# A change to a kernel

A Trainium2 kernel in raw Bass for eight cores. Each change is traced through the code before it is run; then its result is given, and at the end why.

## The inputs

From the reference program:

~~~python
kernel_name = 'mk_prb_d1_jaxref_1024_a22f3e'
def setup_inputs(seed: int = 0):
    np.random.seed(seed)
    _w = jnp.asarray
    def _L0_attn_setup():
        import jax, jax.numpy as jnp
        import numpy as np
        B, N, H = (4, 4096, 1024)
        NUM_HEADS = 16
        HEAD_DIM = H // NUM_HEADS
        EPS = 1e-05
        def _layernorm(x, g, b):
            mu = jnp.mean(x, axis=-1, keepdims=True)
            var = jnp.mean(jnp.square(x - mu), axis=-1, keepdims=True)
            return (x - mu) * jax.lax.rsqrt(var + EPS) * g + b
        key = jax.random.key(seed)
        ks = jax.random.split(key, 12)
        s = 0.02
        return {'x': jax.random.normal(ks[0], (B, N, H), dtype=jnp.float32), 'w_qkv': jax.random.normal(ks[1], (3 * H, H), dtype=jnp.float32) * s, 'b_qkv': jax.random.normal(ks[2], (3 * H,), dtype=jnp.float32) * s, 'w_g1': jax.random.normal(ks[3], (HEAD_DIM, H), dtype=jnp.float32) * s, 'b_g1': jax.random.normal(ks[4], (HEAD_DIM,), dtype=jnp.float32) * s, 'w_g2': jax.random.normal(ks[5], (H, HEAD_DIM), dtype=jnp.float32) * s, 'b_g2': jax.random.normal(ks[6], (H,), dtype=jnp.float32) * s, 'w_out': jax.random.normal(ks[7], (H, H), dtype=jnp.float32) * s, 'b_out': jax.random.normal(ks[8], (H,), dtype=jnp.float32) * s, 'ln_g': jnp.ones((H,), dtype=jnp.float32), 'ln_b': jnp.zeros((H,), dtype=jnp.float32)}
    _L0_attn_in = _L0_attn_setup()
    def _L0_ffn_setup():
        import jax, jax.numpy as jnp
        import numpy as np
        B, T, D, E, TOP_K = (4, 4096, 1024, 8, 2)
        CAPACITY_FACTOR = 1.5
        key = jax.random.key(seed)
        k1, k2, k3 = jax.random.split(key, 3)
        x = jax.random.normal(k1, (B, T, D), dtype=jnp.float32)
        Wr = jax.random.normal(k2, (E, D), dtype=jnp.float32) * 0.02
        We = jax.random.normal(k3, (E, D, D), dtype=jnp.float32) * 0.02
        return {'x': x, 'Wr': Wr, 'We': We}
    _L0_ffn_in = _L0_ffn_setup()
    _d = {
        "L0_attn_x": _L0_attn_in["x"],
        "L0_attn_w_qkv": _L0_attn_in["w_qkv"],
        "L0_attn_b_qkv": _L0_attn_in["b_qkv"],
        "L0_attn_w_g1": _L0_attn_in["w_g1"],
        "L0_attn_b_g1": _L0_attn_in["b_g1"],
        "L0_attn_w_g2": _L0_attn_in["w_g2"],
        "L0_attn_b_g2": _L0_attn_in["b_g2"],
        "L0_attn_w_out": _L0_attn_in["w_out"],
        "L0_attn_b_out": _L0_attn_in["b_out"],
        "L0_attn_ln_g": _L0_attn_in["ln_g"],
        "L0_attn_ln_b": _L0_attn_in["ln_b"],
        "L0_ffn_Wr": _L0_ffn_in["Wr"],
        "L0_ffn_We": _L0_ffn_in["We"],
    }
    _x0 = _d["L0_attn_x"]
    _d["L0_attn_x"] = jax.random.normal(jax.random.fold_in(jax.random.key(seed), 1), (8, 2048, 1024), dtype=_x0.dtype)
    del _x0
    return _d
~~~

## The kernel

This version passes the check below.

~~~python
import contextlib
import numpy as np
import concourse.bass as bass
import concourse.mybir as mybir
from concourse.bass_utils import run_bass_kernel_spmd
F32 = mybir.dt.float32
BF16 = mybir.dt.bfloat16
U32 = mybir.dt.uint32
I32 = mybir.dt.int32
AF = mybir.ActivationFunctionType
ALU = mybir.AluOpType
AX = mybir.AxisListType
T = 2048
D = 1024
HC = 8
NT = 16
NB = 4
E = 8
CAP = 769
ET = 7
SE = ET * 128
NSLOT = E * SE
NJE = E * ET
EPS = 1e-5
class Count:
    def __init__(self, sem):
        self.sem = sem
        self.n = 0
    def up(self, k):
        self.n += k
        return (self, self.n)
class Lane:
    def __init__(self, sem):
        self.count = Count(sem)
        self.steps = []
        self.passed = {}
    def after(self, *toks):
        for tok in toks:
            if tok is None:
                continue
            c, v = tok
            if self.passed.get(c, 0) < v:
                self.passed[c] = v
                self.steps.append((None, c, v))
    def run(self, make, *toks, sig=True):
        self.after(*toks)
        if not sig:
            self.steps.append((make, None, 0))
            return None
        self.steps.append((make, self.count, 1))
        return self.count.up(1)
    def move(self, slot, out, in_, *toks):
        self.after(*toks)
        self.steps.append((lambda eng: eng.dma_start(out=out, in_=in_), slot, 16))
        return slot.up(16)
    def play(self, eng):
        for make, c, v in self.steps:
            if make is None:
                eng.wait_ge(c.sem, v)
            elif c is None:
                make(eng)
            else:
                make(eng).then_inc(c.sem, v)
def build_nc():
    nc = bass.Bass("TRN2", target_bir_lowering=False)
    def din(n, s):
        return nc.dram_tensor(n, s, F32, kind="ExternalInput").ap()
    x_tm = din("x_tm", [T, D])
    wq_t = din("wq_t", [D, D])
    wk_t = din("wk_t", [D, D])
    wv_t = din("wv_t", [D, D])
    wo_t = din("wo_t", [D, D])
    wg1_t = din("wg1_t", [D, 64])
    wg2_t = din("wg2_t", [64, D])
    wr_t = din("wr_t", [D, E])
    we = din("we", [E, D, D])
    bq_d = din("bq_d", [128, HC])
    bk_d = din("bk_d", [128, HC])
    bg1_d = din("bg1_d", [64, 1])
    bg2_d = din("bg2_d", [128, HC])
    bv_d = din("bv_d", [128, D])
    bo_d = din("bo_d", [128, D])
    gam_d = din("gam", [128, HC])
    bet_d = din("bet", [128, HC])
    ltri_d = din("ltri", [128, 128])
    ident_d = din("ident", [128, 128])
    y = nc.dram_tensor("y", [T, D], F32, kind="ExternalOutput").ap()
    xn_d = nc.dram_tensor("xn_d", [T, D], BF16, kind="Internal").ap()
    tab_d = nc.dram_tensor("tab_d", [NSLOT + 128, 1], U32, kind="Internal").ap()
    eo_d = nc.dram_tensor("eo_d", [NSLOT + 128, D], BF16, kind="Internal").ap()
    with contextlib.ExitStack() as ctx:
        def sb(n, s, d):
            return ctx.enter_context(nc.sbuf_tensor(n, s, d))
        def counter(n):
            return Count(ctx.enter_context(nc.semaphore(n)))
        xnt = sb("xnt", [128, NT * D], BF16)
        vq = sb("vq", [128, NT * D], BF16)
        stage = sb("stage", [128, NT * D], BF16)
        wring = [sb(f"wr{i}", [128, HC * D], BF16) for i in range(3)]
        wlate = sb("wlate", [128, 2 * HC * D], BF16)
        wsl = [w[:] for w in wring] + [wlate[:, 0:HC * D], wlate[:, HC * D:2 * HC * D]]
        wv3 = [w.rearrange("p (c o) -> p c o", c=HC) for w in wsl]
        xnT = xnt[:].rearrange("p (c t) -> p c t", c=HC)
        zT = xnT
        v_sb = vq[:].rearrange("p (n d) -> p n d", n=NT)
        qT = vq[:].rearrange("p (c t) -> p c t", c=HC)
        def cut(region, at, n, d=BF16):
            k = 2 if d == F32 else 1
            a = region[:, at // 2: at // 2 + n * k]
            return a.bitcast(d) if d != BF16 else a
        KB = 1024
        xf = [cut(wlate, (16 + i * 4) * KB, D, F32) for i in range(4)]
        xhi = [cut(stage, i * 2 * KB, D) for i in range(4)]
        lo = [cut(stage, (8 + i * 2) * KB, D) for i in range(2)]
        xloT = [cut(stage, (12 + i * 2) * KB, D).rearrange("p (c k) -> p c k", c=HC)
                for i in range(2)]
        xnf = [cut(stage, (16 + i * 4) * KB, D, F32) for i in range(2)]
        xg = [cut(stage, i * 2 * KB, D) for i in range(4)]
        xgT = [cut(stage, (8 + i * 2) * KB, D).rearrange("p (c k) -> p c k", c=HC)
               for i in range(3)]
        eo = [cut(stage, (14 + i * 2) * KB, D) for i in range(3)]
        n_sb = [cut(stage, (20 + i * 2) * KB, D) for i in range(4)]
        gate = [cut(stage, (28 + i) * KB, 512) for i in range(2)]
        t1 = [cut(stage, (30 + i) * KB, 512) for i in range(2)]
        xb = [cut(vq, i * 4 * KB, D, F32) for i in range(5)]
        g0 = [cut(vq, (20 + i * 2) * KB, D) for i in range(2)]
        g1 = [cut(vq, (24 + i * 2) * KB, D) for i in range(2)]
        bo_sb = cut(vq, 28 * KB, D, F32)
        bv_sb = sb("bv_sb", [128, D], F32)
        gh = sb("gh", [64, T], BF16)
        wg1_sb = sb("wg1_sb", [128, HC, 64], BF16)
        wg2_sb = sb("wg2_sb", [64, D], BF16)
        wr_f = sb("wr_f", [128, HC, E], F32)
        wr_hl = sb("wr_hl", [128, HC, 2 * E], BF16)
        ident = sb("ident_sb", [128, 128], BF16)
        ltri = sb("ltri_sb", [128, 128], BF16)
        ones = sb("ones", [128, 128], BF16)
        bq_sb = sb("bq_sb", [128, HC], F32)
        bk_sb = sb("bk_sb", [128, HC], F32)
        bg1_sb = sb("bg1_sb", [64, 1], F32)
        bg2_sb = sb("bg2_sb", [128, HC], F32)
        gam_sb = sb("gam_sb", [128, HC], F32)
        bet_sb = sb("bet_sb", [128, HC], F32)
        eps_sb = sb("eps_sb", [128, 1], F32)
        half_sb = sb("half_sb", [128, 1], F32)
        bst = sb("bst", [128, 2, 2, 6], F32)
        mv = sb("mv", [128, 2, 2], F32)
        sd = sb("sd", [128, 2], F32)
        rs = sb("rs", [128, 2], F32)
        nmr = sb("nmr", [128, 2], F32)
        eT = [sb(f"eT{i}", [128, 512], BF16) for i in range(3)]
        e_sb = [sb(f"e_sb{i}", [128, 512], BF16) for i in range(2)]
        kv_sb = sb("kv_sb", [128, HC, 128], BF16)
        kacc = sb("kacc", [128, 128], F32)
        nm = sb("nm", [128, 32], F32)
        nb = sb("nb", [128, 32], F32)
        zs = sb("zs", [128, 32], F32)
        mn = sb("mn", [128, HC], F32)
        sbs = sb("sbs", [128, 32], F32)
        zw = sb("zw", [128, 4], F32)
        zt = sb("zt", [128, 1], F32)
        rz = sb("rz", [128, 1], F32)
        sr = sb("sr", [128, 4], F32)
        lr2 = sb("lr2", [128, NT, 2 * E], F32)
        lg = sb("lg", [128, NT, E], F32)
        mx = sb("mx", [128, NT, 8], F32)
        mi = sb("mi", [128, NT, 8], U32)
        ef = sb("ef", [128, 2, NT], F32)
        io_i = sb("io_i", [128, E], I32)
        io_f = sb("io_f", [128, E], F32)
        oh = sb("oh", [128, 2, NT * E], F32)
        hb = sb("hb", [128, NT * E], BF16)
        dd = sb("dd", [128, NT], F32)
        ex = sb("ex", [128, NT], F32)
        wt = sb("wt", [128, 2, NT], F32)
        ctmp = sb("ctmp", [128, 2, NT * E], F32)
        cpos = sb("cpos", [128, NT * E], F32)
        pos = sb("pos", [128, 2, NT], F32)
        over = sb("over", [128, 2, NT], F32)
        slot_f = sb("slot_f", [128, 2, NT], F32)
        away = sb("away", [128, 2, NT], F32)
        slot = sb("slot", [128, 2 * NT], U32)
        pz_i = sb("pz_i", [128, 2], I32)
        pz_f = sb("pz_f", [128, 2], F32)
        tid = sb("tid", [128, NT], I32)
        pos_i = sb("pos_i", [128, 2 * NT], I32)
        prow = sb("prow", [128, 2 * NT], I32)
        pcol = sb("pcol", [128, 2 * NT], I32)
        trow_f = sb("trow_f", [128, 2, NT], F32)
        tcol_f = sb("tcol_f", [128, 2, NT], F32)
        trow = sb("trow", [128, 2 * NT], U32)
        tabs = sb("tabs", [128, NJE], U32)
        tz = sb("tz", [128, NJE + 1], U32)
        with nc.psum_tensor("PS", [128, 4096], F32) as PS:
            bank = [PS[:, 512 * b: 512 * (b + 1)] for b in range(8)]
            bankh = [b.bitcast(BF16) for b in bank]
            btok = [None] * 8
            PE = Lane(ctx.enter_context(nc.semaphore("s_pe")))
            DV = Lane(ctx.enter_context(nc.semaphore("s_dv")))
            AC = Lane(ctx.enter_context(nc.semaphore("s_ac")))
            GP = Lane(ctx.enter_context(nc.semaphore("s_gp")))
            SP = Lane(ctx.enter_context(nc.semaphore("s_sp")))
            def mm(out, l, r, start, stop, *toks, sig=False):
                return PE.run(lambda e: e.matmul(out, l, r, start=start, stop=stop),
                              *toks, sig=sig)
            def tr(out, in_, *toks, sig=False):
                return PE.run(lambda e: e.transpose(out, in_, ident[:]), *toks, sig=sig)
            def act(out, in_, func, *toks, bias=0.0, scale=1.0, acc=None):
                if acc is None:
                    return AC.run(lambda e: e.activation(out, in_, func, bias=bias, scale=scale),
                                  *toks)
                return AC.run(lambda e: e.activation(out, in_, func, bias=bias, scale=scale,
                                                     accum_out=acc), *toks)
            def tcopy(lane, out, in_, *toks):
                if lane is AC:
                    return AC.run(lambda e: e.copy(out, in_), *toks)
                return lane.run(lambda e: e.tensor_copy(out, in_), *toks)
            def tt(lane, out, a, b, op, *toks):
                return lane.run(lambda e: e.tensor_tensor(out, a, b, op), *toks)
            def ts(lane, out, a, s1, op0, s2, op1, *toks):
                if op1 is None:
                    return lane.run(lambda e: e.tensor_scalar(out, a, s1, None, op0=op0), *toks)
                return lane.run(lambda e: e.tensor_scalar(out, a, s1, s2, op0=op0, op1=op1),
                                *toks)
            def stt(lane, out, a, s, b, op0, op1, *toks):
                return lane.run(lambda e: e.scalar_tensor_tensor(out, a, s, b, op0=op0, op1=op1),
                                *toks)
            def mset(lane, out, v, *toks):
                return lane.run(lambda e: e.memset(out, v), *toks)
            c_small = counter("c_small")
            c_smal2 = counter("c_smal2")
            c_x = [counter(f"c_x{i}") for i in range(4)]
            c_w = [counter(f"c_w{i}") for i in range(5)]
            c_wb = counter("c_wb")
            c_xd = [counter(f"c_xd{i}") for i in range(4)]
            def load_x(t, *toks):
                return SP.move(c_x[t % 4], xf[t % 4], x_tm[128 * t:128 * (t + 1), :], *toks)
            x_tok = {t: load_x(t) for t in range(4)}
            for dst, src in ((wr_f[:], wr_t.rearrange("(c p) e -> p c e", p=128)),
                             (bk_sb[:], bk_d), (bq_sb[:], bq_d), (bg1_sb[:], bg1_d),
                             (bg2_sb[:], bg2_d), (gam_sb[:], gam_d), (bet_sb[:], bet_d),
                             (bv_sb[:], bv_d)):
                t_small = AC.move(c_small, dst, src)
            mset(DV, eps_sb[:], EPS)
            mset(DV, half_sb[:], -0.5)
            mset(DV, ones[:], 1.0)
            t_const = mset(DV, kv_sb[:], 0.0)
            t_zero = AC.move(counter("c_zero"), eo_d[NSLOT:NSLOT + 128, :],
                             kv_sb[:].rearrange("p c k -> p (c k)"), t_const)
            GP.move(c_smal2, ident[:], ident_d)
            GP.move(c_smal2, ltri[:], ltri_d)
            tk = {}
            t_sm2 = GP.move(c_smal2, wr_hl[:, :, 0:E], wr_t.rearrange("(c p) e -> p c e", p=128))
            def w_half(slot, src, h, *toks):
                return GP.move(c_w[slot] if h == 0 else c_wb, wv3[slot][:, :, 512 * h:512 * (h + 1)],
                               src.rearrange("(c p) o -> p c o", p=128)[:, :, 512 * h:512 * (h + 1)],
                               *toks)
            def w_load(slot, src, *toks):
                return GP.move(c_w[slot], wv3[slot], src.rearrange("(c p) o -> p c o", p=128), *toks)
            t_wv = [w_half(0, wv_t, 0), w_half(0, wv_t, 1)]
            GP.run(lambda e: e.iota(io_i[:], [[1, E]], base=0, channel_multiplier=0))
            GP.run(lambda e: e.iota(pz_i[:], [[0, 2]], base=NSLOT, channel_multiplier=1))
            t_iota = GP.run(lambda e: e.iota(tid[:], [[128, NT]], base=0, channel_multiplier=1))
            t_tz = mset(GP, tz[:], 0)
            tk["tab0"] = SP.move(counter("c_tz"), tab_d.rearrange("(p j) o -> p (j o)", p=128),
                                 tz[:], t_tz)
            t_wk = w_load(1, wk_t)
            c_wg = counter("c_wg")
            GP.move(c_wg, wg1_sb[:], wg1_t.rearrange("(c p) o -> p c o", p=128))
            t_wg = GP.move(c_wg, wg2_sb[:], wg2_t)
            t_wq = w_load(2, wq_t)
            t_wrlo = tt(DV, wr_hl[:, :, E:2 * E], wr_f[:], wr_hl[:, :, 0:E], ALU.subtract,
                        t_small, t_sm2)
            tcopy(DV, io_f[:], io_i[:], t_iota)
            t_iof = tcopy(DV, pz_f[:], pz_i[:])
            stat = {}
            xnf_tok = {}
            hi_tok = {}
            lo_tok = {}
            evh = {}
            evl = {}
            trl = {}
            trh = {}
            xd_tok = {}
            rt = {}
            v_tok = {}
            def h_stats(t):
                s = t % 2
                b0 = DV.run(lambda e: e.bn_stats(bst[:, s, 0, :], xf[t % 4][:, 0:512]),
                            x_tok[t], stat.get(t - 2))
                b1 = DV.run(lambda e: e.bn_stats(bst[:, s, 1, :], xf[t % 4][:, 512:1024]))
                m = DV.run(lambda e: e.bn_aggr(mv[:, s, :], bst[:, s, :, :].rearrange(
                    "p a b -> p (a b)")), b1)
                q = act(sd[:, s:s + 1], mv[:, s, 1:2], AF.Sqrt, m, t_const,
                        bias=eps_sb[:, 0:1])
                r = DV.run(lambda e: e.reciprocal(rs[:, s:s + 1], sd[:, s:s + 1]), q)
                n = ts(DV, nmr[:, s:s + 1], mv[:, s, 0:1], rs[:, s:s + 1], ALU.mult,
                       -1.0, ALU.mult, r)
                xnf_tok[t] = act(xnf[s], xf[t % 4], AF.Identity, n, lo_tok.get(t - 2),
                                 bias=nmr[:, s:s + 1], scale=rs[:, s:s + 1])
                stat[t] = xnf_tok[t]
                if t + 4 < NT:
                    x_tok[t + 4] = load_x(t + 4, xnf_tok[t])
            def h_hi(t):
                hi_tok[t] = tcopy(DV, xhi[t % 4], xnf[t % 2], xnf_tok[t], trh.get(t - 4),
                                  lo_tok.get(t - 4), xd_tok.get(t - 4))
                lo_tok[t] = tt(GP, lo[t % 2], xnf[t % 2], xhi[t % 4], ALU.subtract,
                               hi_tok[t], trl.get(t - 2))
                xd_tok[t] = SP.move(c_xd[t % 4], xn_d[128 * t:128 * (t + 1), :], xhi[t % 4],
                                    hi_tok[t])
            def h_trans(t, src, b, dst, tok, after):
                for c in range(HC):
                    p = tr(bankh[b][:, 128 * c:128 * (c + 1)], src[:, 128 * c:128 * (c + 1)],
                           tok, btok[b], t_sm2, sig=(c == HC - 1))
                btok[b] = tcopy(DV, dst, bankh[b].rearrange("p (c k) -> p c k", c=HC), p, after)
                return p, btok[b]
            def h_v(t):
                for h in range(2):
                    b = 3 + 2 * (t % 2) + h
                    for c in range(HC):
                        p = mm(bank[b], xnT[:, c, 128 * t:128 * (t + 1)],
                               wv3[0][:, c, 512 * h:512 * (h + 1)], c == 0, c == HC - 1,
                               t_wv[h], evh[t], btok[b], sig=(c == HC - 1))
                    v_tok[t] = btok[b] = tcopy(AC, v_sb[:, t, 512 * h:512 * (h + 1)], bank[b], p)
            def h_router(t):
                lgt = bank[7][:, 16 * t:16 * (t + 1)]
                for c in range(HC):
                    mm(lgt, xnT[:, c, 128 * t:128 * (t + 1)], wr_hl[:, c, :], c == 0, False,
                       t_wrlo)
                for c in range(HC):
                    rt[t] = mm(lgt[:, 0:E], xloT[t % 2][:, c, :], wr_hl[:, c, 0:E], False,
                               c == HC - 1, evl[t], sig=(c == HC - 1))
            h_stats(0)
            for s in range(NT + 1):
                if s + 1 < NT:
                    h_stats(s + 1)
                if s < NT:
                    h_hi(s)
                if s >= 1:
                    trl[s - 1], evl[s - 1] = h_trans(s - 1, lo[(s - 1) % 2], 2, xloT[(s - 1) % 2],
                                                     lo_tok[s - 1], rt.get(s - 3))
                    h_v(s - 1)
                if s < NT:
                    trh[s], evh[s] = h_trans(s, xhi[s % 4], s % 2, xnT[:, :, 128 * s:128 * (s + 1)],
                                        hi_tok[s], None)
                if s >= 1:
                    h_router(s - 1)
            t_xnT = evh[NT - 1]
            t_head_pe = rt[NT - 1]
            t_head_lo = evl[NT - 1]
            route = []
            def piece(f):
                route.append(f)
            def r_logits():
                a = tcopy(DV, lr2[:].rearrange("p n e -> p (n e)"), bank[7][:, 0:256], rt[NT - 1])
                btok[7] = a
                tk["lg"] = tt(DV, lg[:], lr2[:, :, 0:E], lr2[:, :, E:2 * E], ALU.add, a)
            piece(r_logits)
            def r_top(lo_t, hi_t):
                def f():
                    for t in range(lo_t, hi_t):
                        tk["mx"] = DV.run(lambda e, t=t: e.max(mx[:, t, :], lg[:, t, :]), tk["lg"])
                    for t in range(lo_t, hi_t):
                        tk["mi"] = DV.run(lambda e, t=t: e.max_index(mi[:, t, :], mx[:, t, :],
                                                                     lg[:, t, :]), tk["mx"])
                return f
            for q in range(4):
                piece(r_top(4 * q, 4 * q + 4))
            def r_onehot():
                for k in range(2):
                    a = tcopy(DV, ef[:, k, :], mi[:, :, k], tk["mi"])
                    tk["oh"] = tt(DV, oh[:, k, :].rearrange("p (n e) -> p n e", e=E),
                                  ef[:, k, :].rearrange("p (n o) -> p n o", o=1).broadcast_to(
                                      [128, NT, E]),
                                  io_f[:].rearrange("p (o e) -> p o e", o=1).broadcast_to(
                                      [128, NT, E]), ALU.is_equal, a, t_iof)
                tk["hb"] = tt(DV, hb[:], oh[:, 0, :], oh[:, 1, :], ALU.add, tk["oh"])
                tk["dd"] = tt(DV, dd[:], mx[:, :, 1], mx[:, :, 0], ALU.subtract)
            piece(r_onehot)
            def r_count():
                mm(bank[7][:, 0:128], ltri[:], hb[:], True, False, tk["hb"], btok[7], t_const)
                for s in range(1, NT):
                    p = mm(bank[7][:, 8 * s:128], ones[:], hb[:, 0:128 - 8 * s], False, s == NT - 1,
                           sig=(s == NT - 1))
                e = act(ex[:], dd[:], AF.Exp, tk["dd"])
                btok[7] = tk["cp"] = tcopy(DV, cpos[:], bank[7][:, 0:128], p)
                a = ts(DV, wt[:, 0, :], ex[:], 1.0, ALU.add, None, None, e)
                a = DV.run(lambda e: e.reciprocal(wt[:, 0, :], wt[:, 0, :]), a)
                tk["wt"] = tt(DV, wt[:, 1, :], ex[:], wt[:, 0, :], ALU.mult, a)
            piece(r_count)
            def away_to(of, c, b):
                d = ts(DV, away[:], of[:], -1.0, ALU.mult, pz_f[:, 0:1], ALU.add, c, t_iof)
                d = tt(DV, away[:], away[:], over[:], ALU.mult, d, b)
                tk["aw"] = tt(DV, of[:], of[:], away[:], ALU.add, d)
                return of[:]
            def r_table():
                p3 = "p k n -> p (k n)"
                a = tcopy(DV, pos_i[:], pos[:].rearrange(p3), tk["pos"])
                b = DV.run(lambda e: e.tensor_single_scalar(pcol[:], pos_i[:], 7,
                                                            ALU.arith_shift_right), a)
                a = DV.run(lambda e: e.tensor_single_scalar(prow[:], pos_i[:], 127,
                                                            ALU.bitwise_and), a)
                a = tcopy(DV, trow_f[:].rearrange(p3), prow[:], a)
                b = tcopy(DV, tcol_f[:].rearrange(p3), pcol[:], b)
                b = stt(DV, tcol_f[:], ef[:], float(ET), tcol_f[:], ALU.mult, ALU.add, b)
                a = stt(DV, trow_f[:], trow_f[:], float(NJE), tcol_f[:], ALU.mult, ALU.add, a, b)
                tk["ti"] = tcopy(DV, trow[:], away_to(trow_f, a, tk["ov"]).rearrange(p3), tk["aw"])
            def r_slots():
                for k in range(2):
                    tk["ct"] = tt(DV, ctmp[:, k, :], oh[:, k, :], cpos[:], ALU.mult, tk["cp"])
                a = DV.run(lambda e: e.reduce_sum(
                    pos[:].rearrange("p k n -> p (k n)"),
                    ctmp[:].rearrange("p k (n e) -> p (k n) e", e=E), axis=AX.X), tk["ct"])
                tk["pos"] = a
                b = tk["ov"] = ts(DV, over[:], pos[:], float(CAP), ALU.is_ge, None, None, a)
                c = stt(DV, slot_f[:], ef[:], float(SE), pos[:], ALU.mult, ALU.add)
                tk["si"] = tcopy(DV, slot[:], away_to(slot_f, c, b).rearrange("p k n -> p (k n)"),
                                 tk["aw"])
            piece(r_slots)
            c_sc = counter("c_sc")
            def r_scatter():
                t_tab0 = tk["tab0"]
                for t in range(NT):
                    for k in range(2):
                        GP.after(tk["ti"], t_tab0)
                        col = k * NT + t
                        GP.steps.append((lambda e, t=t, col=col: e.indirect_dma_start(
                            out=tab_d, out_offset=bass.IndirectOffsetOnAxis(
                                ap=trow[:, col:col + 1], axis=0),
                            in_=tid[:, t:t + 1].bitcast(U32), in_offset=None), c_sc, 16))
                        tk["sc"] = c_sc.up(16)
                tk["tab"] = SP.move(counter("c_tab"), tabs[:],
                                    tab_d[0:NSLOT, :].rearrange("(p j) o -> p (j o)", p=128),
                                    tk["sc"])
            piece(r_table)
            piece(r_scatter)
            t_v = v_tok[NT - 1]
            NJ = HC * NB
            nb_tok = {}
            ex_tok = {}
            et_tok = {}
            kv_pe = {}
            kf_tok = {}
            for b in range(8):
                pass
            def k_proj(j):
                ch, b = j // NB, j % NB
                bk = j % 3
                for c in range(HC):
                    p = mm(bank[bk], wv3[1][:, c, 128 * ch:128 * (ch + 1)],
                           xnT[:, c, 512 * b:512 * (b + 1)], c == 0, c == HC - 1,
                           t_wk, t_xnT, btok[bk], sig=(c == HC - 1))
                a = DV.run(lambda e: e.tensor_reduce(nm[:, j:j + 1], bank[bk], AX.X, ALU.max,
                                                     negate=True), p)
                nb_tok[j] = ts(DV, nb[:, j:j + 1], nm[:, j:j + 1], bk_sb[:, ch:ch + 1],
                               ALU.subtract, bk_sb[:, ch:ch + 1], ALU.add, a, t_small)
                ex_tok[j] = act(eT[j % 3][:], bank[bk], AF.Exp, nb_tok[j], kv_tr.get(j - 3),
                                bias=nb[:, j:j + 1], acc=zs[:, j:j + 1])
                btok[bk] = ex_tok[j]
            kv_tr = {}
            def k_trans(j):
                bk = 3 + j % 2
                for i in range(4):
                    p = tr(bankh[bk][:, 128 * i:128 * (i + 1)], eT[j % 3][:, 128 * i:128 * (i + 1)],
                           ex_tok[j], btok[bk], sig=(i == 3))
                kv_tr[j] = p
                et_tok[j] = btok[bk] = tcopy(DV, e_sb[j % 2][:], bankh[bk][:, 0:512], p,
                                             kv_pe.get(j - 2))
            def k_kv(j):
                ch, b = j // NB, j % NB
                bk = 5 + ch % 2
                for i in range(4):
                    p = mm(bank[bk][:, 128 * b:128 * (b + 1)], e_sb[j % 2][:, 128 * i:128 * (i + 1)],
                           v_sb[:, 4 * b + i, 128 * ch:128 * (ch + 1)], i == 0, i == 3,
                           et_tok[j], t_v, btok[bk] if b == 0 else None, sig=(i == 3))
                kv_pe[j] = p
                if b == NB - 1:
                    k_final(ch, bk, p)
            def k_final(ch, bk, p):
                q = slice(NB * ch, NB * ch + NB)
                a = DV.run(lambda e: e.tensor_reduce(mn[:, ch:ch + 1], nm[:, q], AX.X, ALU.min),
                           kf_tok.get(ch - 1))
                s = act(sbs[:, q], nm[:, q], AF.Exp, a, bias=mn[:, ch:ch + 1], scale=-1.0)
                a = tt(DV, zw[:], sbs[:, q], zs[:, q], ALU.mult, s)
                a = DV.run(lambda e: e.reduce_sum(zt[:], zw[:], axis=AX.X), a)
                a = DV.run(lambda e: e.reciprocal(rz[:], zt[:]), a)
                a = ts(DV, sr[:], sbs[:, q], rz[:, 0:1], ALU.mult, None, None, a)
                a = ts(DV, kacc[:], bank[bk][:, 0:128], sr[:, 0:1], ALU.mult, None, None, a, p)
                for b in range(1, NB):
                    a = stt(DV, kacc[:], bank[bk][:, 128 * b:128 * (b + 1)], sr[:, b:b + 1],
                            kacc[:], ALU.mult, ALU.add, a)
                btok[bk] = a
                for h in range(2):
                    r = slice(64 * h, 64 * h + 64)
                    kf_tok[ch] = tt(DV, kv_sb[r, ch, r], kacc[r, r],
                                    bv_sb[r, 128 * ch + 64 * h:128 * ch + 64 * h + 64], ALU.add,
                                    a, t_zero, t_small)
            for j in range(NJ + 3):
                if j < NJ:
                    k_proj(j)
                if 2 <= j < NJ + 2:
                    k_trans(j - 2)
                if j >= 3:
                    k_kv(j - 3)
                if route and j >= 1:
                    route.pop(0)()
            t_kv = kf_tok[HC - 1]
            q_tok = {}
            for j in range(NJ):
                oc, b = j // NB, j % NB
                bk = j % 4
                for c in range(HC):
                    p = mm(bank[bk], wv3[2][:, c, 128 * oc:128 * (oc + 1)],
                           xnT[:, c, 512 * b:512 * (b + 1)], c == 0, c == HC - 1,
                           t_wq, btok[bk], sig=(c == HC - 1))
                q_tok[j] = btok[bk] = act(qT[:, oc, 512 * b:512 * (b + 1)], bank[bk], AF.Silu, p,
                                          bias=bq_sb[:, oc:oc + 1])
            t_q = q_tok[NJ - 1]
            g_tok = {}
            for b in range(NB):
                bk = 4 + b % 2
                for c in range(HC):
                    p = mm(bank[bk][0:64, :], wg1_sb[:, c, :], xnT[:, c, 512 * b:512 * (b + 1)],
                           c == 0, c == HC - 1, t_wg, btok[bk], sig=(c == HC - 1))
                g_tok[b] = btok[bk] = ts(DV, gh[:, 512 * b:512 * (b + 1)], bank[bk][0:64, :],
                                         bg1_sb[:, 0:1], ALU.add, None, None, p, t_small)
            t_xn_free = p
            t_we = {}
            we_free = {}
            def load_we(e, slot, *toks):
                t_we[e] = w_load(slot, we[e:e + 1, :, :].rearrange("e a b -> (e a) b"), *toks)
            wslot = {}
            order = [3, 4, 0, 1, 2]
            for e in range(E):
                wslot[e] = order[e % 5]
            load_we(0, 3)
            load_we(1, 4, stat[NT - 1])
            load_we(2, 0, v_tok[NT - 1])
            load_we(3, 1, kv_pe[NJ - 1])
            load_we(4, 2, t_xn_free)
            n_tok = {}
            ntr = {}
            at_stat = {}
            z_tok = None
            gi = 0
            zsig = {}
            zmul = {}
            def a_out(t):
                b, i, s = t // 4, t % 4, t % 2
                for h in range(2):
                    bk = 2 * s + h
                    for c in range(4):
                        ch = 4 * h + c
                        p = mm(bank[bk][:, 128 * c:128 * (c + 1)], qT[:, ch, 128 * t:128 * (t + 1)],
                               kv_sb[:, ch, :], True, True, t_q, t_kv, btok[bk], sig=(c == 3))
                    m = DV.run(lambda e, h=h, bk=bk: e.bn_stats(bst[:, s, h, :], bank[bk]), p)
                m = DV.run(lambda e: e.bn_aggr(mv[:, s, :], bst[:, s, :, :].rearrange(
                    "p a b -> p (a b)")), m, at_stat.get(t - 2))
                a = ts(DV, sd[:, s:s + 1], mv[:, s, 1:2], EPS, ALU.add, None, None, m)
                r = tt(GP, rs[:, s:s + 1], sd[:, s:s + 1], half_sb[:], ALU.pow, a)
                n = ts(DV, nmr[:, s:s + 1], mv[:, s, 0:1], rs[:, s:s + 1], ALU.mult,
                       -1.0, ALU.mult, r)
                n_tok[t] = act(n_sb[i], PS[:, 1024 * s:1024 * (s + 1)], AF.Identity, n,
                               ntr.get(b - 1), lo_tok[NT - 1], t_head_pe, bias=nmr[:, s:s + 1], scale=rs[:, s:s + 1])
                at_stat[t] = n_tok[t]
                btok[2 * s] = btok[2 * s + 1] = n_tok[t]
                return p
            for b in range(NB):
                for i in range(4):
                    t_qfree = a_out(4 * b + i)
                for c in range(HC):
                    bk = 4 + gi % 2
                    g2 = gi % 2
                    p = mm(bank[bk], wg2_sb[0:64, 128 * c:128 * (c + 1)],
                           gh[:, 512 * b:512 * (b + 1)], True, True, g_tok[NB - 1], btok[bk],
                           sig=True)
                    zsig[gi] = btok[bk] = act(gate[g2], bank[bk], AF.Sigmoid, p, zmul.get(gi - 2),
                                              bias=bg2_sb[:, c:c + 1])
                    bk = 6 + gi % 2
                    for i in range(4):
                        p = tr(bankh[bk][:, 128 * i:128 * (i + 1)], n_sb[i][:, 128 * c:128 * (c + 1)],
                               n_tok[4 * b + i], btok[bk], sig=(i == 3))
                    ntr[b] = p
                    btok[bk] = ts(DV, t1[g2], bankh[bk][:, 0:512], gam_sb[:, c:c + 1], ALU.mult,
                                  bet_sb[:, c:c + 1], ALU.add, p, zmul.get(gi - 2))
                    zmul[gi] = tt(DV, zT[:, c, 512 * b:512 * (b + 1)], t1[g2], gate[g2], ALU.mult,
                                  btok[bk], zsig[gi], t_xn_free)
                    gi += 1
            t_z = zmul[gi - 1]
            c_xg = [counter(f"c_xg{i}") for i in range(4)]
            c_eo = [counter(f"c_eo{i}") for i in range(3)]
            xg_tok = {}
            xtr = {}
            xgt_tok = {}
            mo_pe = {}
            eo_tok = {}
            st_tok = {}
            def row0(j):
                return (j // ET) * SE + (j % ET) * 128
            def m_load(j):
                GP.after(tk["tab"], xtr.get(j - 4), *[xd_tok[t] for t in range(NT - 4, NT)])
                GP.steps.append((lambda e: e.indirect_dma_start(
                    out=xg[j % 4], out_offset=None, in_=xn_d,
                    in_offset=bass.IndirectOffsetOnAxis(ap=tabs[:, j:j + 1], axis=0)),
                    c_xg[j % 4], 16))
                xg_tok[j] = c_xg[j % 4].up(16)
            def m_trans(j):
                bk = j % 2
                for c in range(HC):
                    p = tr(bankh[bk][:, 128 * c:128 * (c + 1)], xg[j % 4][:, 128 * c:128 * (c + 1)],
                           xg_tok[j], btok[bk], sig=(c == HC - 1))
                xtr[j] = p
                xgt_tok[j] = btok[bk] = tcopy(AC, xgT[j % 3],
                                              bankh[bk].rearrange("p (c k) -> p c k", c=HC), p,
                                              mo_pe.get(j - 3))
            def m_out(j):
                e = j // ET
                for h in range(2):
                    bk = 2 + 2 * (j % 3) + h
                    for c in range(HC):
                        p = mm(bank[bk], xgT[j % 3][:, c, :],
                               wv3[wslot[e]][:, c, 512 * h:512 * (h + 1)], c == 0, c == HC - 1,
                               t_we[e], xgt_tok[j], btok[bk], sig=(c == HC - 1))
                    lane = DV if h == 0 else AC
                    eo_tok[(j, h)] = btok[bk] = tcopy(lane, eo[j % 3][:, 512 * h:512 * (h + 1)],
                                                      bank[bk], p, st_tok.get(j - 3))
                mo_pe[j] = p
                st_tok[j] = SP.move(c_eo[j % 3], eo_d[row0(j):row0(j) + 128, :], eo[j % 3],
                                    eo_tok[(j, 0)], eo_tok[(j, 1)])
                if j % ET == ET - 1:
                    if e + 5 < E:
                        load_we(e + 5, wslot[e], p)
                    elif e + 5 == E:
                        tk["wo_slot"] = wslot[e]
                        tk["wo"] = w_load(wslot[e], wo_t, p)
            for j in range(4):
                m_load(j)
            m_trans(0)
            for j in range(NJE):
                if j + 1 < NJE:
                    m_trans(j + 1)
                if j + 4 < NJE:
                    m_load(j + 4)
                m_out(j)
            t_st = [st_tok[NJE - 1], st_tok[NJE - 2], st_tok[NJE - 3]]
            c_xb = [counter(f"c_xb{i}") for i in range(5)]
            c_g0 = [counter(f"c_g0{i}") for i in range(2)]
            c_g1 = [counter(f"c_g1{i}") for i in range(2)]
            c_y = [counter(f"c_y{i}") for i in range(5)]
            t_bo = SP.move(counter("c_bo"), bo_sb, bo_d, t_qfree)
            xb_tok = {}
            xo_tok = {}
            ga = {}
            gb = {}
            r1 = {}
            y_tok = {}
            fin = {}
            def gather(done, dst, col, *toks):
                GP.after(*toks)
                GP.steps.append((lambda e: e.indirect_dma_start(
                    out=dst, out_offset=None, in_=eo_d,
                    in_offset=bass.IndirectOffsetOnAxis(ap=slot[:, col:col + 1], axis=0)),
                    done, 16))
                return done.up(16)
            def o_fetch(t):
                xb_tok[t] = SP.move(c_xb[t % 5], xb[t % 5], x_tm[128 * t:128 * (t + 1), :],
                                    t_qfree, y_tok.get(t - 5))
                ga[t] = gather(c_g0[t % 2], g0[t % 2], t, t_qfree, tk["si"], t_zero, *t_st,
                               r1.get((t - 2, 0)))
                gb[t] = gather(c_g1[t % 2], g1[t % 2], NT + t, r1.get((t - 2, 1)))
                xo_tok[t] = tt(GP, xb[t % 5], xb[t % 5], bo_sb, ALU.add, xb_tok[t], t_bo)
            def o_sum(t):
                a = stt(DV, xb[t % 5], g0[t % 2], wt[:, 0, t:t + 1], xb[t % 5], ALU.mult, ALU.add,
                        ga[t], xo_tok[t], tk["wt"])
                r1[(t, 0)] = a
                r1[(t, 1)] = stt(DV, xb[t % 5], g1[t % 2], wt[:, 1, t:t + 1], xb[t % 5], ALU.mult,
                                 ALU.add, gb[t], a)
            o_fetch(0)
            o_fetch(1)
            for t in range(NT):
                o_sum(t)
                if t + 2 < NT:
                    o_fetch(t + 2)
                s = t % 4
                for h in range(2):
                    bk = 2 * s + h
                    for c in range(HC):
                        p = mm(bank[bk], zT[:, c, 128 * t:128 * (t + 1)],
                               wv3[tk["wo_slot"]][:, c, 512 * h:512 * (h + 1)], c == 0, c == HC - 1,
                               tk["wo"], t_z, btok[bk], sig=(c == HC - 1))
                a = tt(DV, xb[t % 5], PS[:, 1024 * s:1024 * (s + 1)], xb[t % 5], ALU.add,
                       p, r1[(t, 1)])
                btok[2 * s] = btok[2 * s + 1] = a
                y_tok[t] = AC.move(c_y[t % 5], y[128 * t:128 * (t + 1), :], xb[t % 5], a)
            for t in range(NT - 5, NT):
                AC.after(y_tok[t])
            with nc.Block() as block:
                @block.tensor
                def _(eng):
                    PE.play(eng)
                @block.vector
                def _(eng):
                    DV.play(eng)
                @block.scalar
                def _(eng):
                    AC.play(eng)
                @block.sync
                def _(eng):
                    SP.play(eng)
                @block.gpsimd
                def _(eng):
                    GP.play(eng)
    return nc
_NC_CACHE = None
def kernel(L0_attn_x, L0_attn_w_qkv, L0_attn_b_qkv, L0_attn_w_g1, L0_attn_b_g1,
           L0_attn_w_g2, L0_attn_b_g2, L0_attn_w_out, L0_attn_b_out, L0_attn_ln_g,
           L0_attn_ln_b, L0_ffn_Wr, L0_ffn_We):
    global _NC_CACHE
    def f(a):
        return np.asarray(a, np.float32)
    def tr(a):
        return np.ascontiguousarray(f(a).T)
    def cols(a):
        return np.ascontiguousarray(f(a).reshape(HC, 128).T)
    def rows(a):
        return np.ascontiguousarray(np.broadcast_to(f(a)[None, :], (128, D)))
    x = f(L0_attn_x)
    w_qkv = f(L0_attn_w_qkv)
    b_qkv = f(L0_attn_b_qkv)
    shared = {
        "wq_t": tr(w_qkv[0:D]),
        "wk_t": tr(w_qkv[D:2 * D]),
        "wv_t": tr(w_qkv[2 * D:3 * D]),
        "wg1_t": tr(L0_attn_w_g1),
        "wg2_t": tr(L0_attn_w_g2),
        "wo_t": tr(L0_attn_w_out),
        "wr_t": tr(L0_ffn_Wr),
        "we": np.ascontiguousarray(f(L0_ffn_We)),
        "bq_d": cols(b_qkv[0:D]),
        "bk_d": cols(b_qkv[D:2 * D]),
        "bv_d": rows(b_qkv[2 * D:3 * D]),
        "bg1_d": np.ascontiguousarray(f(L0_attn_b_g1)[:, None]),
        "bg2_d": cols(L0_attn_b_g2),
        "bo_d": rows(L0_attn_b_out),
        "gam": cols(L0_attn_ln_g),
        "bet": cols(L0_attn_ln_b),
        "ltri": np.triu(np.ones((128, 128), np.float32), 1),
        "ident": np.eye(128, dtype=np.float32),
    }
    in_maps = []
    for b in range(8):
        m = dict(shared)
        m["x_tm"] = np.ascontiguousarray(x[b])
        in_maps.append(m)
    if _NC_CACHE is None:
        _NC_CACHE = build_nc()
    res = run_bass_kernel_spmd(_NC_CACHE, in_maps, core_ids=list(range(8)))
    return np.stack([np.asarray(r["y"], np.float32) for r in res.results], axis=0)
~~~

## The check

Each version is built for the chip and then run in the instruction-level simulator with its race detector on. The run must end, and the outputs must be finite and agree with the reference within bounds. A version can fail by a data race, a semaphore race, a deadlock, NaN or inf, wrong values, a read of memory that it has not written, or a refusal by the build. The simulator fills memory that was never written with NaN and refuses most reads of bytes that still belong to an earlier tile.

## Change 1, to the kernel above

~~~diff
--- before.py
+++ after.py
@@ -53,10 +53,33 @@
         self.after(*toks)
         self.steps.append((lambda eng: eng.dma_start(out=out, in_=in_), slot, 16))
         return slot.up(16)
-    def play(self, eng):
+    @contextlib.contextmanager
+    def when(self, key, floor):
+        outer, known, at = self.steps, dict(self.passed), {}
+        self.steps = []
+        yield
         for make, c, v in self.steps:
+            if make is not None and c is not None:
+                at[c] = at.get(c, 0) + v
+        skip = [(c, c.n - k, k) for c, k in at.items()]
+        outer.append((("when", key, floor, self.steps, skip), None, 0))
+        self.steps = outer
+        self.passed = known
+    def play(self, eng, steps=None, vals=None):
+        for make, c, v in (self.steps if steps is None else steps):
             if make is None:
                 eng.wait_ge(c.sem, v)
+            elif isinstance(make, tuple) and make[0] == "read":
+                vals = [eng.value_load(make[1][0:1, k:k + 1]) for k in range(E)]
+            elif isinstance(make, tuple):
+                _, key, floor, body, skip = make
+                with eng.If(vals[key] > floor):
+                    self.play(eng, body, vals)
+                with eng.Else():
+                    for d, base, k in skip:
+                        if base > 0:
+                            eng.wait_ge(d.sem, base)
+                        eng.sem_inc(d.sem, k)
             elif c is None:
                 make(eng)
             else:
@@ -115,6 +138,7 @@
         xloT = [cut(stage, (12 + i * 2) * KB, D).rearrange("p (c k) -> p c k", c=HC)
                 for i in range(2)]
         xnf = [cut(stage, (16 + i * 4) * KB, D, F32) for i in range(2)]
+        nil = cut(stage, 30 * KB, D)
         xg = [cut(stage, i * 2 * KB, D) for i in range(4)]
         xgT = [cut(stage, (8 + i * 2) * KB, D).rearrange("p (c k) -> p c k", c=HC)
                for i in range(3)]
@@ -191,6 +215,7 @@
         trow = sb("trow", [128, 2 * NT], U32)
         tabs = sb("tabs", [128, NJE], U32)
         tz = sb("tz", [128, NJE + 1], U32)
+        cnt_i = sb("cnt_i", [128, E], I32)
         with nc.psum_tensor("PS", [128, 4096], F32) as PS:
             bank = [PS[:, 512 * b: 512 * (b + 1)] for b in range(8)]
             bankh = [b.bitcast(BF16) for b in bank]
@@ -262,6 +287,7 @@
             GP.run(lambda e: e.iota(pz_i[:], [[0, 2]], base=NSLOT, channel_multiplier=1))
             t_iota = GP.run(lambda e: e.iota(tid[:], [[128, NT]], base=0, channel_multiplier=1))
             t_tz = mset(GP, tz[:], 0)
+            t_nil = mset(GP, nil, 0.0)
             tk["tab0"] = SP.move(counter("c_tz"), tab_d.rearrange("(p j) o -> p (j o)", p=128),
                                  tz[:], t_tz)
             t_wk = w_load(1, wk_t)
@@ -383,7 +409,11 @@
                     p = mm(bank[7][:, 8 * s:128], ones[:], hb[:, 0:128 - 8 * s], False, s == NT - 1,
                            sig=(s == NT - 1))
                 e = act(ex[:], dd[:], AF.Exp, tk["dd"])
-                btok[7] = tk["cp"] = tcopy(DV, cpos[:], bank[7][:, 0:128], p)
+                for s in range(NT):
+                    q = mm(bank[7][:, 128:128 + E], ones[:], hb[:, 8 * s:8 * s + 8], s == 0,
+                           s == NT - 1, sig=(s == NT - 1))
+                tk["cp"] = tcopy(DV, cpos[:], bank[7][:, 0:128], p, q)
+                btok[7] = tk["cnt"] = tcopy(DV, cnt_i[:], bank[7][:, 128:128 + E], q)
                 a = ts(DV, wt[:, 0, :], ex[:], 1.0, ALU.add, None, None, e)
                 a = DV.run(lambda e: e.reciprocal(wt[:, 0, :], wt[:, 0, :]), a)
                 tk["wt"] = tt(DV, wt[:, 1, :], ex[:], wt[:, 0, :], ALU.mult, a)
@@ -434,6 +464,12 @@
                                     tk["sc"])
             piece(r_table)
             piece(r_scatter)
+            c_ez = counter("c_ez")
+            for e in range(E):
+                tk["ez"] = SP.move(
+                    c_ez, eo_d[e * SE + 512:(e + 1) * SE, :].rearrange("(k p) d -> p k d", p=128),
+                    nil.rearrange("p (o d) -> p o d", o=1).broadcast_to([128, ET - 4, D]),
+                    t_nil, stat[NT - 1])
             t_v = v_tok[NT - 1]
             NJ = HC * NB
             nb_tok = {}
@@ -538,6 +574,8 @@
             load_we(2, 0, v_tok[NT - 1])
             load_we(3, 1, kv_pe[NJ - 1])
             load_we(4, 2, t_xn_free)
+            DV.after(tk["ez"])
+            SP.after(tk["ez"])
             n_tok = {}
             ntr = {}
             at_stat = {}
@@ -597,14 +635,41 @@
             st_tok = {}
             def row0(j):
                 return (j // ET) * SE + (j % ET) * 128
+            lanes = (PE, DV, AC, SP)
+            for lane in lanes:
+                lane.after(tk["cnt"])
+                lane.steps.append((("read", cnt_i), None, 0))
+            SURE = 4
+            @contextlib.contextmanager
+            def tile(j, *on):
+                with contextlib.ExitStack() as st:
+                    if j % ET >= SURE:
+                        for lane in on:
+                            st.enter_context(lane.when(j // ET, 128 * (j % ET)))
+                    yield
             def m_load(j):
-                GP.after(tk["tab"], xtr.get(j - 4), *[xd_tok[t] for t in range(NT - 4, NT)])
+                m_load_now(j)
+            def m_trans(j):
+                with tile(j, PE, AC):
+                    m_trans_now(j)
+            def m_out(j):
+                with tile(j, PE, DV, AC, SP):
+                    p = m_out_now(j)
+                e = j // ET
+                if j % ET == ET - 1:
+                    if e + 5 < E:
+                        load_we(e + 5, wslot[e], p)
+                    elif e + 5 == E:
+                        tk["wo_slot"] = wslot[e]
+                        tk["wo"] = w_load(wslot[e], wo_t, p)
+            def m_load_now(j):
+                GP.after(tk["tab"], xg_tok.get(j - 4), xtr.get(j - 4), *[xd_tok[t] for t in range(NT - 4, NT)])
                 GP.steps.append((lambda e: e.indirect_dma_start(
                     out=xg[j % 4], out_offset=None, in_=xn_d,
                     in_offset=bass.IndirectOffsetOnAxis(ap=tabs[:, j:j + 1], axis=0)),
                     c_xg[j % 4], 16))
                 xg_tok[j] = c_xg[j % 4].up(16)
-            def m_trans(j):
+            def m_trans_now(j):
                 bk = j % 2
                 for c in range(HC):
                     p = tr(bankh[bk][:, 128 * c:128 * (c + 1)], xg[j % 4][:, 128 * c:128 * (c + 1)],
@@ -613,7 +678,7 @@
                 xgt_tok[j] = btok[bk] = tcopy(AC, xgT[j % 3],
                                               bankh[bk].rearrange("p (c k) -> p c k", c=HC), p,
                                               mo_pe.get(j - 3))
-            def m_out(j):
+            def m_out_now(j):
                 e = j // ET
                 for h in range(2):
                     bk = 2 + 2 * (j % 3) + h
@@ -627,12 +692,7 @@
                 mo_pe[j] = p
                 st_tok[j] = SP.move(c_eo[j % 3], eo_d[row0(j):row0(j) + 128, :], eo[j % 3],
                                     eo_tok[(j, 0)], eo_tok[(j, 1)])
-                if j % ET == ET - 1:
-                    if e + 5 < E:
-                        load_we(e + 5, wslot[e], p)
-                    elif e + 5 == E:
-                        tk["wo_slot"] = wslot[e]
-                        tk["wo"] = w_load(wslot[e], wo_t, p)
+                return p
             for j in range(4):
                 m_load(j)
             m_trans(0)
~~~

### Trace

**Step 1: the hunks in order.**
- `Lane.when` and `play`: one lane's steps become a conditional body with an Else that waits and increments; `play` gains "read" and "when" entries.
- `nil`: bytes 30–32 KB of `stage`.
- `cnt_i`: [128, 8] int32, 32 bytes per partition.
- `t_nil`: GP memset of `nil`.
- `r_count`: 16 more matmuls into `bank[7][:, 128:136]`, then a copy to `cnt_i`.
- `c_ez`: eight SP DMAs of zeros into `eo_d`.
- `DV.after(tk["ez"])` and `SP.after(tk["ez"])` before the z phase.
- Four lanes read `cnt_i`; `tile` guards tiles with `j % ET >= 4`.
- `m_load` also waits for `xg_tok.get(j-4)`; the weight loads move out of the guarded body.

**Step 2: space.** The large regions take 180224 bytes. `bv_sb`, `gh`, `wg1_sb` and `wg2_sb` bring 191488. Router weights, the three matrices, biases and statistics bring 193076. `eT`, `e_sb` and `kv_sb` bring 200244. `kacc` through `sr` bring 201340. Routing tensors up to `cpos` bring 207164, and the rest up to `tz` 209104. With `cnt_i` the sum is 209136, against about 208 KiB. Margin: about 3,700 bytes, more than small alignment gaps plausibly need.

**Step 3: is the count right?** `hb` is tile-major, eight experts per tile, so `hb[:, 8*s:8*s+8]` is tile s. `ones` as stationary operand sums partitions, so every row of columns 128:136 holds expert totals. The first matmul has start=True, which in bank 7 clears written-bits over the whole bank. Could that spoil the prefix counts in columns 0:128? The Trainium skill's PSUM page says `first_mm` clears bits and not data, and that group's last matmul, `s == NT - 1`, is issued earlier. Nothing accumulates there afterwards, so its data stands.

The copy to `cpos` waits for `p, q`, so DVE does not read bank 7 while the new matmuls write it. `cnt_i` follows and becomes `btok[7]`. The integers reach at most 2048, exact in fp32.

**Step 4: `nil` and its DMAs.** The memset writes 30–32 KB. Head users of `stage` are `xhi` 0–8, `lo` 8–12, `xloT` 12–16 and `xnf` 16–24, so none overlap. The next user is `t1`, at 30 and 31 KB, written by DV. Could `t1` overwrite the source while a DMA reads it? `DV.after(tk["ez"])` waits for c_ez ≥ 128, all eight increments of 16, a full count that no partial set can reach.

Shapes: rows `e*896+512` to `(e+1)*896` are 384 = 3·128, viewed as [128, 3, 1024]; the source broadcasts to [128, 3, 1024] in bf16. The source repeats and no destination element does. These DMAs write the same rows that later stores write; `SP.after(tk["ez"])` precedes those stores. The zero rows NSLOT onward are untouched. Their waits, `t_nil` and `stat[NT-1]`, come from GP and AC work that needs nothing later on SP, so no cycle forms.

**Step 5: the guard.** Tile 4 of an expert holds rows 512–639 and runs if count > 512; tile 6 runs if count > 768. Slot positions kept are 0..768 since `over` is `>= 769`. A count of 769 or more has slot 768 in tile 6, and 769 > 768 holds. A count of 512 uses rows 0–511, tiles 0–3, all unconditional. Overflow goes to the NSLOT rows. Hence no gathered row belongs to a skipped tile.

All lanes read the same `cnt_i`, each after `lane.after(tk["cnt"])`. `r_count` is the seventh route piece, popped at j=7 of the k loop, so the token exists. `vals` is set in the outer `play` and handed to the recursive call.

**Step 6: semaphores on a skip, first trip j=4.** `m_trans(4)` contains one PE signal and one AC signal; `m_out(4)` two PE, one DV, one AC, and 16 on `c_eo[1]`. At exit `skip` is `(c, c.n - k, k)`. The Else waits for the lane's own earlier signals, then adds k. For `c_eo[1]` the only earlier store is j=1, so base is 16, then SP adds 16 to reach 32; the guarded move would also reach 32. Could the early increment fill in for an unfinished DMA? `eng.wait_ge(d.sem, base)` precedes it, so the full earlier count has arrived.

For PE, base covers the last signalled matmul, and matmuls complete in program order, so the whole earlier PE work is complete.

**Step 7: waits hidden in a skipped body.** A wait in a body must not count as done later. `known = dict(self.passed)` is taken at entry and restored at exit, so later steps repeat it. Does anything need ordering that ran only through the skipped tile?
- `xg`: the load of j+4 formerly relied on PE having waited for load j. When PE skips, `xtr[j]` says nothing of that DMA. The added `xg_tok.get(j - 4)` on GP covers the write-after-write; for j=8 it waits for c_xg[0] ≥ 32.
- `xgT[j % 3]`: AC waits for `mo_pe.get(j-3)`, whose skipped value implies all earlier PE reads.
- Banks 0 and 1 are always drained by AC; banks 2+2r by DV, 3+2r by AC. The drain lane per bank is fixed, so a skipped token still implies the previous drain.
- `eo[j % 3]`: DV and AC wait for `st_tok.get(j-3)`, which is the c_eo value of step 6.
- Weights: `load_we(e+5, wslot[e], p)` waits for the PE value at tile 6, reached after every PE read of the slot, run or skipped.

**Step 8: middle and last trips.** At j=27 (expert 3, tile 6) every lane may skip while GP still loads; its table entries are real tokens or 0, in bounds. At j=55, `c_eo[1]` is completed by either path. `t_st` takes the final values of all three counters. SP raises them only after `SP.after(tk["ez"])` and GP waits for these full counts, so the GP gathers are ordered behind zeros and stores alike. Loads 52–55 may go unread; nothing reuses 0–8 KB afterwards.

**Step 9: deadlock.** Each Else waits only for its own lane's or its own DMA's past. GP has no guarded part, and in the tile loop its waits are for PE values and DMA counts that both branches supply. Since all four lanes compare the same integer, no lane runs a body whose partner skips it.

**Step 10: builder calls.** `eng.value_load`, `eng.If(vals[key] > floor)`, `eng.Else()` and `eng.sem_inc` are unseen, and the Trainium skill does not say how they build. `cnt_i` is in SBUF, which every engine reads. This residual doubt is the main one.

**Step 11: weighing.** No fault was found. The riskiest new access is the `xg` reload after an unread load, closed by `xg_tok.get(j - 4)`; next are the early increments, closed by `eng.wait_ge(d.sem, base)`. The forecast is a pass, with some doubt kept for the conditional calls.

Verdict before the run: it passes the check (chance of passing: 83 in 100).

### Result

The version passed the check. It also gave the right result on a Trainium2 chip.

## Why change 1 passed

A near version failed with a data race:

~~~text
PsumBankConflict: PSUM bank conflict (core 0): DVE READ(PS) and the earlier PE WRITE(PS) both use PSUM bank 7, partitions 0-31, and nothing orders them: the earlier instruction is PE instruction #908 and engine DVE is only synchronized with PE instructions through #892.
Prior Instruction I-1061 :  PE Matmult out=[dt.float32@PS_set+3712:[[4096, 128], [1, 8]]] in=[dt.bfloat16@hb_set+120:[[128, 128], [1, 8]], dt.bfloat16@ones_set:[[128, 128], [1, 128]]] start_tensor_calc=False stop_tensor_calc=True tile_size=(128, 128) tile_position=(0, 0)  update:S[s_pe]++1
[cut]
~~~

From that version to this one (the hunks that bear on the fault; 7 others are left out):

~~~diff
--- before.py
+++ after.py
@@ -411,5 +413,5 @@
                     q = mm(bank[7][:, 128:128 + E], ones[:], hb[:, 8 * s:8 * s + 8], s == 0,
                            s == NT - 1, sig=(s == NT - 1))
-                tk["cp"] = tcopy(DV, cpos[:], bank[7][:, 0:128], p)
+                tk["cp"] = tcopy(DV, cpos[:], bank[7][:, 0:128], p, q)
                 btok[7] = tk["cnt"] = tcopy(DV, cnt_i[:], bank[7][:, 128:128 + E], q)
                 a = ts(DV, wt[:, 0, :], ex[:], 1.0, ALU.add, None, None, e)
~~~

The weakest place is `bank[7]` in `r_count`. The change adds 16 matmuls into `bank[7][:, 128:128 + E]` behind the prefix-count group, while DVE still has to copy columns 0:128 to `cpos`. The columns are disjoint, but the bank and quadrants are shared. The PSUM page of the Trainium skill decides it: two engines must not access one bank and quadrant at once, even at disjoint columns.

The near version copied with `p` alone. Its message puts the DVE read against PE #908, with DVE synchronized through #892. The gap of 16 is the new group. `PS_set+3712` is 7·512 + 128, and `hb_set+120` is 8·15, so #908 is its last matmul. The printed line `tcopy(DV, cpos[:], bank[7][:, 0:128], p, q)` adds the wait for that signal. The message does not name the DVE instruction, but the `cpos` copy is the likely one: the `cnt_i` copy already waits for `q`.

The conditional tiles hold because each Else waits for `base` before `eng.sem_inc(d.sem, k)`, and `m_load_now` waits for `xg_tok.get(j - 4)` even if PE skipped the earlier tile. The near version's run does not exercise what that last wait prevents: not run separately.

The trace in hindsight. The forecast was right, but one statement is false: Step 8 says that loads 52–55 may go unread. Load 52 is tile 3 of expert 7 (52 = 7·7 + 3), which is below `SURE` and always read, so only loads 53–55 may go unread; the conclusion does not change, since nothing reuses 0–8 KB afterwards. Step 3 decided it: the `cpos` copy waits for `p, q`, so DVE stays out of bank 7 while PE writes it. Steps 6 and 7 close the skipped increments and the `xg` reload. Recounted: 209136 bytes against about 208 KiB; `c_ez` reaches 128; at j=4 `c_eo[1]` goes from 16 to 32; at j=8 the `c_xg[0]` wait is 32. Step 10 left the unseen conditional and `value_load` calls open, and Step 2 guessed at alignment gaps; the simulator pass settles that they build and run there, the chip result that they work on the chip. Step 11 ranked the `xg` reload riskiest, while the near version broke at bank 7.

To carry over. When a second matmul group is added to a PSUM bank whose earlier group is still to be evacuated, check that every read of that bank and quadrant by another engine either waits for the last matmul of the new group too or is itself waited for by the new group, even where the columns are disjoint.
